# A change to a kernel

A Trainium2 kernel in raw Bass for eight cores. Each change is traced through the code before it is run; then its result is given, and at the end why.

## The inputs

From the reference program:

~~~python
kernel_name = 'mk_prb_d1_jaxref_1024_f3efc2'
def setup_inputs(seed: int = 0):
    np.random.seed(seed)
    _w = jnp.asarray
    def _L0_attn_setup():
        import jax, jax.numpy as jnp
        import numpy as np
        NUM_HEADS = 16
        DIM = 1024
        HARMONICS = 32
        B, L = (2, 2048)
        def holo_linear(x, basis, phase, amp):
            resonance = jnp.einsum('bli,hi->blh', x, basis)
            w = amp * jnp.cos(phase)
            return jnp.einsum('blh,oh->blo', resonance, w)
        key = jax.random.key(seed)
        ks = jax.random.split(key, 13)
        two_pi = 2.0 * np.pi
        def make_proj(k0, k1):
            basis = jax.random.normal(k0, (HARMONICS, DIM), dtype=jnp.float32)
            basis = basis / jnp.linalg.norm(basis, axis=1, keepdims=True)
            phase = jax.random.normal(k1, (DIM, HARMONICS), dtype=jnp.float32) * two_pi
            amp = jnp.ones((DIM, HARMONICS), dtype=jnp.float32) / HARMONICS
            return (basis, phase, amp)
        x = jax.random.normal(ks[0], (B, L, DIM), dtype=jnp.float32)
        bq, pq, aq = make_proj(ks[1], ks[2])
        bk, pk, ak = make_proj(ks[3], ks[4])
        bv, pv, av = make_proj(ks[5], ks[6])
        bo, po, ao = make_proj(ks[7], ks[8])
        return {'x': x, 'basis_q': bq, 'phase_q': pq, 'amp_q': aq, 'basis_k': bk, 'phase_k': pk, 'amp_k': ak, 'basis_v': bv, 'phase_v': pv, 'amp_v': av, 'basis_o': bo, 'phase_o': po, 'amp_o': ao}
    _L0_attn_in = _L0_attn_setup()
    def _L0_ffn_setup():
        import jax, jax.numpy as jnp
        import numpy as np
        B, S, D = (1, 2048, 1024)
        E, K, F = (8, 2, 1408)
        NS = 2
        SCALE = 2.5
        def _swiglu_mlp(x, wg, wu, wd):
            return jax.nn.silu(x @ wg) * (x @ wu) @ wd
        key = jax.random.key(seed)
        ks = jax.random.split(key, 8)
        s = 0.02
        return {'hidden_states': jax.random.normal(ks[0], (B, S, D), jnp.float32), 'gate_w': jax.random.normal(ks[1], (E, D), jnp.float32) * s, 'w_gate': jax.random.normal(ks[2], (E, D, F), jnp.float32) * s, 'w_up': jax.random.normal(ks[3], (E, D, F), jnp.float32) * s, 'w_down': jax.random.normal(ks[4], (E, F, D), jnp.float32) * s, 'sw_gate': jax.random.normal(ks[5], (D, F * NS), jnp.float32) * s, 'sw_up': jax.random.normal(ks[6], (D, F * NS), jnp.float32) * s, 'sw_down': jax.random.normal(ks[7], (F * NS, D), jnp.float32) * s}
    _L0_ffn_in = _L0_ffn_setup()
    _d = {
        "L0_attn_x": _L0_attn_in["x"],
        "L0_attn_basis_q": _L0_attn_in["basis_q"],
        "L0_attn_phase_q": _L0_attn_in["phase_q"],
        "L0_attn_amp_q": _L0_attn_in["amp_q"],
        "L0_attn_basis_k": _L0_attn_in["basis_k"],
        "L0_attn_phase_k": _L0_attn_in["phase_k"],
        "L0_attn_amp_k": _L0_attn_in["amp_k"],
        "L0_attn_basis_v": _L0_attn_in["basis_v"],
        "L0_attn_phase_v": _L0_attn_in["phase_v"],
        "L0_attn_amp_v": _L0_attn_in["amp_v"],
        "L0_attn_basis_o": _L0_attn_in["basis_o"],
        "L0_attn_phase_o": _L0_attn_in["phase_o"],
        "L0_attn_amp_o": _L0_attn_in["amp_o"],
        "L0_ffn_gate_w": _L0_ffn_in["gate_w"],
        "L0_ffn_w_gate": _L0_ffn_in["w_gate"],
        "L0_ffn_w_up": _L0_ffn_in["w_up"],
        "L0_ffn_w_down": _L0_ffn_in["w_down"],
        "L0_ffn_sw_gate": _L0_ffn_in["sw_gate"],
        "L0_ffn_sw_up": _L0_ffn_in["sw_up"],
        "L0_ffn_sw_down": _L0_ffn_in["sw_down"],
    }
    _x0 = _d["L0_attn_x"]
    _d["L0_attn_x"] = jax.random.normal(jax.random.fold_in(jax.random.key(seed), 1), (8, 2048, 1024), dtype=_x0.dtype)
    del _x0
    return _d
~~~

## The kernel

This version passes the check below. Parts that the changes do not touch are left out, as marked.

~~~python
import numpy as np
from contextlib import ExitStack
import concourse.bass as bass
import concourse.mybir as mybir
from concourse.bass_utils import run_bass_kernel_spmd
F32 = mybir.dt.float32
BF16 = mybir.dt.bfloat16
I32 = mybir.dt.int32
AF = mybir.ActivationFunctionType
ALU = mybir.AluOpType
AX = mybir.AxisListType.X
T = 2048
D = 1024
NC8 = 8
NT = 16
NTG = 4
NHEAD = 16
HARM = 32
E = 8
NFM = 11
# ... lines 21 to 24 left out
BIG = 100.0
EPS_LN = 1e-5
TWO_PI = 6.283185307179586
# ... lines 28 to 33 stand in the diff
SHORT = 32
SGRP = ((0, 384), (384, 384), (768, 384), (1152, 256))
WPIECES = 6
# ... lines 37 to 39 left out
NG = NHEAD // 4
KEYS = [(qb, g, kc) for qb in range(NTG) for g in range(NG) for kc in range(NT)]
NKEY = len(KEYS)
NSTEP = 2 * NKEY
NUNIT = NFS * NTG
# ... lines 45 to 49 left out
def blocks_done(s):
    def after(k):
        return max(0, min(4 * NUNIT, (k + 1 - FILL0) * 4 * NUNIT // (FILL1 - FILL0)))
    return after(s // 2)
def step_of(q):
    return min(s for s in range(NSTEP) if blocks_done(s) > q)
def units_at(s, part):
# ... lines 57 to 67 stand in the diff
    "dxa", "dxb", "t_dn", "v_o", "doa", "dob",
    "t_g", "t_u", "t_gt", "t_x0", "t_x1", "t_y", "a_si", "a_x0", "a_x1", "a_y",
    "v_g", "v_gt", "v_y", "d_g00", "d_g01", "d_g1", "d_g2", "g_scd",
    "dwg_first", "dwu_first", "dwd_first", "dwg_second", "dwu_second", "dwd_second", "d_cast",
    "dwg0", "dwg1", "dwu0", "dwu1", "dwd0", "dwd1",
) + tuple(f"d_gr{b}_{e}" for b in range(2) for e in range(8)) + tuple(f"d_sc_{e}" for e in range(8))
def build_nc():
    nc = bass.Bass("TRN2", target_bir_lowering=False)
    x_h = nc.dram_tensor("x", [T, D], F32, kind="ExternalInput")
    par_h = nc.dram_tensor("par", [128, NPAR], F32, kind="ExternalInput")
# ... lines 78 to 88 left out
    def sb(name, shape, dtype, stack, side=None):
        if side is None:
            return stack.enter_context(nc.sbuf_tensor(name, shape, dtype))
        return stack.enter_context(nc.sbuf_tensor(name, shape, dtype, side=side))
# ... lines 93 to 96 left out
    ident_f = sb("ident_f", [128, 128], F32, so)
    onesrow = sb("onesrow", [1, 128], BF16, so)
    epsln = sb("epsln", [128, 1], F32, so)
    bias128 = sb("bias128", [128, 1], F32, so)
# ... lines 101 to 105 left out
    tok_idx = sb("tok_idx", [128, 128], I32, so)
    ntile = sb("ntile", [128, 8], I32, so)
# ... lines 108 to 110 left out
    mark_s = sb("mark_s", [128, 4 * E + 2], F32, so)
    w_bd = sb("w_bd", [128, D], BF16, so)
    reso4 = sb("reso4", [128, T], BF16, so)
    st1 = ExitStack()
    w_bf = sb("w_bf", [128, 4 * 256], BF16, st1)
    w_am = sb("w_am", [32, 512], BF16, st1)
    basq = sb("basq", [128, NC8 * HARM], BF16, st1)
    bask4 = sb("bask4", [128, NC8 * 128], BF16, st1)
    baso4 = sb("baso4", [128, NC8 * 128], BF16, st1)
    rhs48 = sb("rhs48", [128, NC8 * 48], BF16, st1)
# ... lines 121 to 129 stand in the diff
    xnh_tm = [sb(f"xnh_tm{b}", [128, D], BF16, st1) for b in range(4)]
    xnl_tm = [sb(f"xnl_tm{b}", [128, D], BF16, st1) for b in range(2)]
    xnl_t = [sb(f"xnl_t{b}", [128, D], BF16, st1) for b in range(2)]
# ... lines 133 to 136 left out
    nbias = [sb(f"nbias{b}", [128, 1], F32, st1) for b in range(2)]
    resq = [sb(f"resq{b}", [HARM, 512], BF16, st1) for b in range(2)]
    colmax = sb("colmax", [128, 20], F32, st1)
# ... lines 140 to 146 stand in the diff
    mk1 = sb("mk1", [128, 128], F32, st1)
    mk2 = sb("mk2", [128, 128], F32, st1)
# ... lines 149 to 159 left out
    nrow_i = sb("nrow_i", [128, 8], I32, st1)
# ... lines 161 to 173 left out
    p_q = [pt(f"p_q{b}", [128, 512], F32, st1p) for b in range(2)]
    p_g8 = [pt(f"p_g8{b}", [128, 512], F32, st1p) for b in range(2)]
# ... lines 176 to 181 left out
    xnh_fm = sb("xnh_fm", [128, NC8 * T], BF16, st_x)
# ... lines 183 to 189 left out
    qp = sb("qp", [128, NG * T], BF16, st_a)
    resk4 = sb("resk4", [128, T], BF16, st_a)
# ... lines 192 to 200 left out
    p_s = [pt(f"p_s{b}", [128, 1024], F32, st2p) for b in range(2)]
# ... lines 202 to 243 left out
    def fm(th, c, tg):
        return th[:, c * T + tg * 512: c * T + tg * 512 + 512]
# ... lines 246 to 297 left out
    def slot_col(th, e, t, w=1):
        return th[:, (e * MT + t) * w:(e * MT + t + 1) * w]
    def weight_piece(e, j):
# ... lines 301 to 303 left out
        c0, c1 = dst
        to = (weg, weu, wed)[kind][b]
        w = D if kind == 2 else 1408
        return (to.ap()[:, c0 * w:c1 * w].rearrange("p (c f) -> p c f", c=c1 - c0),
                src.rearrange("(c p) f -> p c f", p=128))
    def weight_rows(e, j, tensors):
        kind = j // 2
        c0, c1 = ((0, 4), (4, 8), (0, 4), (4, 8), (0, 6), (6, NFM))[j]
        return kind, (c0, c1), tensors[kind][e, c0 * 128:c1 * 128, :]
    def weights_there(e):
# ... lines 314 to 319 stand in the diff
                mm = te.transpose(bank[:, c * 128:(c + 1) * 128], src[:, c * 128:(c + 1) * 128],
                                  ident_bf[:])
# ... lines 322 to 361 left out
        def expert(e):
# ... lines 363 to 437 left out
            def short_tile():
# ... lines 439 to 441 left out
                te.wait_ge(S["a_x1"], 15 * e + LAST)
# ... lines 443 to 501 left out
        def head_matrices():
            te.wait_ge(S["v_w"], 1)
# ... lines 504 to 520 left out
        def high_transposes(i):
            te.wait_ge(S["v_xnh"], i + 1)
            if i >= 2:
                te.wait_ge(S["a_fm"], i - 1)
# ... lines 525 to 528 left out
        def low_transposes(i):
            te.wait_ge(S["g_xnl"], i + 1)
            if i >= 2:
                te.wait_ge(S["a_xl"], i - 1)
# ... lines 533 to 536 left out
        def logits_and_v(i):
            te.wait_ge(S["a_fm"], i + 1)
            te.wait_ge(S["a_xl"], i + 1)
            if i >= 2:
                te.wait_ge(S["v_lg"], i - 1)
            elif i == 0:
                te.wait_ge(S["v_params"], 1)
            for c in range(NC8):
                te.matmul(p_g8[i % 2][:, 0:48], xnh_fm[:, c * T + i * 128:c * T + i * 128 + 128],
                          rhs48[:, c * 48:(c + 1) * 48], start=(c == 0), stop=False)
            for c in range(NC8):
                mm = te.matmul(p_g8[i % 2][:, 0:8], xnl_t[i % 2][:, c * 128:(c + 1) * 128],
                               rhs48[:, c * 48:c * 48 + 8], start=False, stop=(c == NC8 - 1))
            mm.then_inc(S["t_g8"], 1)
        def project_k(tg):
            te.wait_ge(S["a_fm"], 4 * tg + 4)
            if tg == 0:
# ... lines 554 to 561 stand in the diff
            te.wait_ge(S["a_fm"], 4 * tg + 4)
            if tg == 0:
# ... lines 564 to 571 stand in the diff
            te.wait_ge(S["a_rq"], tg + 1)
            for g in (2 * pair, 2 * pair + 1):
                if g == 0:
                    te.wait_ge(S["v_k"], tg + 1)
                elif g == 2:
                    te.wait_ge(S["a_qp"], 2 * tg + 1)
                elif g == 3:
                    te.wait_ge(S["v_qp"], 2 * tg + 1)
                te.matmul(p_q[g % 2][:, :], w_am[:, g * 128:(g + 1) * 128], resq[tg % 2][:, :],
                          start=True, stop=True).then_inc(S["t_qp"], 1)
        def tokens_done(j):
            if j == 4:
                head_matrices()
            if j >= 5 and j % 4 == 1:
                project_k(j // 4 - 1)
            elif j >= 6 and j % 4 == 2:
                project_q(j // 4 - 1)
            elif j >= 7 and j % 4 == 3:
                queries(j // 4 - 1, 0)
            elif j >= 8 and j % 4 == 0:
                queries(j // 4 - 2, 1)
        for i in range(NT):
            high_transposes(i)
            if i >= 1:
                low_transposes(i - 1)
            if i >= 3:
# ... lines 598 to 619 stand in the diff
            if s >= 2:
                te.wait_ge(S["a_exp"], s - 1)
            for j in range(2):
                r0 = 32 * (2 * pr + j)
                mm = te.matmul(p_s[pr][:, j * 512:(j + 1) * 512],
                               resk4[r0:r0 + 32, kc * 128:(kc + 1) * 128],
# ... lines 626 to 631 stand in the diff
            if kc == 0 and k >= NT:
                te.wait_ge(S["v_pv"], 2 * (k // NT))
            for bank, lhs in ((p_pv[0], resv[:, kc * HARM:(kc + 1) * HARM]),
                              (p_pv[1], ones_sq[:, 0:32])):
                for j in range(4):
                    mm = te.matmul(bank[32 * j:32 * j + 32, :], lhs,
# ... lines 638 to 640 left out
        def gate_up_block(q):
            m, part = q // 4, q % 4
            f, tg = m // NTG, m % NTG
            b, f0 = (f // 2) % 2, (f % 2) * 128
            if part == 1 and m in LS_UNITS:
                e = LS_UNITS.index(m)
                te.wait_ge(S["v_gl"], m)
                te.wait_ge(S["v_oh"], 2 * e + 2)
                for i in range(NT):
                    mm = te.matmul(p_f[1][:, 0:MT * NV], oh_p[:, i * 128:(i + 1) * 128],
                                   oh_v[:, i * MT * NV:(i + 1) * MT * NV],
                                   start=(i == 0), stop=(i == NT - 1))
                mm.then_inc(S["t_ls"], 1)
            if part == 0:
                if m % 8 == 0:
                    te.wait_ge(S[f"dws{b}"], 32 * (f // 4 + 1))
                if m >= 1:
                    te.wait_ge(S["v_h"], m)
                if m == RK_UNIT:
                    te.wait_ge(S["v_mask"], 1)
                    te.matmul(p_f[0][:, 0:128], triu[:], msk[:], start=True, stop=False)
                    te.matmul(p_f[0][:, 0:128], ones_sq[:], cum2[:, 0:128],
                              start=False, stop=True)
                    te.matmul(p_f[0][:, 128:136], ones_sq[:], cum2[:, 128:136],
                              start=True, stop=True).then_inc(S["t_rk"], 1)
                    te.wait_ge(S["v_rk"], 1)
            elif part == 2 and m in LS_UNITS:
                te.wait_ge(S["v_ls"], LS_UNITS.index(m) + 1)
            elif part == 2 and m >= 1:
                te.wait_ge(S["v_gl"], m)
            ws = ws_g if part < 2 else ws_u
            for c in range(4 * (part % 2), 4 * (part % 2) + 4):
                mm = te.matmul(p_f[part // 2][:, :],
                               ws[b][:, c * 256 + f0:c * 256 + f0 + 128], fm(xnh_fm, c, tg),
                               start=(c == 0), stop=(c == NC8 - 1))
            if part == 1:
# ... lines 677 to 688 stand in the diff
                te.wait_ge(S["v_pv"], 2 * NTG * NG)
            else:
                te.wait_ge(S["a_ro"], tg)
            te.wait_ge(S["v_rn"], NG * (tg + 1))
            for g in range(NG):
                mm = te.matmul(p_pv[0][:, :], gt4[:, g * 128:(g + 1) * 128],
                               qp[:, g * T + tg * 512:g * T + tg * 512 + 512],
                               start=(g == 0), stop=(g == NG - 1))
# ... lines 697 to 727 left out
    def vector_program(v, S):
        own = 0
        def chain(inst):
            nonlocal own
            own += 1
            inst.then_inc(S["v_self"], 1)
        v.wait_ge(S["g_iota"], 1)
# ... lines 735 to 739 left out
        v.memset(ones_sq[:], 1.0).then_inc(S["v_const"], 1)
        def expert(e):
            k0 = e * MT
            def tile(t):
                k = k0 + t
                def glu(blk):
# ... lines 746 to 751 left out
                    v.scalar_tensor_tensor(g_tm[k % 2][:, f0:f0 + fn], silu[n % 2][:, 0:fn],
                                           list_w[:, k:k + 1],
                                           p_u[n % 2][:, 0:fn],
                                           ALU.mult, ALU.mult).then_inc(S["v_g"], 1)
                def g_copy(blk, bank):
# ... lines 757 to 760 left out
                    v.tensor_copy(gT[k % 2][:, f0:f0 + fn], bank[:, 0:fn]).then_inc(S["v_gt"], 1)
# ... lines 762 to 768 left out
                if t >= 2:
                    v.wait_ge(S[f"d_sc_{e}"], 16 * (t - 1))
                elif e >= 1:
                    v.wait_ge(S["g_scd"], e)
                v.tensor_copy(y_sb[k % 2][:, 512:1024], p_y[1][:, :]).then_inc(S["v_y"], 1)
            def short_tile():
# ... lines 775 to 780 left out
                v.scalar_tensor_tensor(g_tm[k % 2][:, 0:384], silu[1][:, 0:384],
                                       w4[:, e:e + 1], p_u[1][:, 0:384],
                                       ALU.mult, ALU.mult).then_inc(S["v_g"], 3 * left)
# ... lines 784 to 787 left out
                v.wait_ge(S[f"d_sc_{e}"], 16 * (LAST - 1))
# ... lines 789 to 808 left out
        def rstd_nbias(i):
# ... lines 810 to 813 left out
            chain(v.reciprocal(rstd[b][:], std[b][:]))
            v.wait_ge(S["v_self"], own)
# ... lines 816 to 828 stand in the diff
                            ALU.mult).then_inc(S["v_w"], 1)
        def col(c0, n):
            return par[:, c0:c0 + NC8 * n].rearrange("p (c h) -> p c h", c=NC8)
        rhs_v = rhs48.ap().rearrange("p (c h) -> p c h", c=NC8)
        def bases(part):
            if part == 0:
                v.wait_ge(S["d_par"], 32)
                chain(v.tensor_copy(rhs_v[:, :, 0:8], col(C_GW, 8)))
                v.tensor_copy(rhs_v[:, :, 16:48], col(C_BV, HARM))
                v.wait_ge(S["v_self"], own)
                chain(v.tensor_tensor(gwd.ap().rearrange("p (c h) -> p c h", c=NC8), col(C_GW, 8),
                                      rhs_v[:, :, 0:8], ALU.subtract))
                v.wait_ge(S["v_self"], own)
                v.tensor_copy(rhs_v[:, :, 8:16],
                              gwd.ap().rearrange("p (c h) -> p c h", c=NC8)
                              ).then_inc(S["v_params"], 1)
                v.tensor_copy(basq[:], par[:, C_BQ:C_BQ + 256])
            else:
                dst, c0 = ((baso4, C_BO), (bask4, C_BK))[part - 1]
                v.tensor_copy(dst.ap().rearrange("p (c r h) -> p c r h", c=NC8, r=4),
                              bass.AP(par, c0, [[NPAR, 128], [HARM, NC8], [0, 4], [1, HARM]]))
        def matrices_out():
            v.wait_ge(S["t_m"], 2)
            v.tensor_copy(w_am[:], p_q[0][0:32, :]).then_inc(S["v_m"], 1)
            v.tensor_copy(gt4[:], p_q[1][:, :]).then_inc(S["v_m"], 1)
        def logits_out(i):
            v.wait_ge(S["t_g8"], i + 1)
            v.tensor_reduce(lg_all[:, i * 8:(i + 1) * 8],
                            bass.AP(p_g8[i % 2], 0, [[512, 128], [1, 8], [8, 2]]), AX, ALU.add)
            v.tensor_copy(resv[:, i * HARM:(i + 1) * HARM],
# ... lines 859 to 865 stand in the diff
        def query_out(tg, g):
# ... lines 867 to 881 stand in the diff
            if i >= 4:
                v.wait_ge(S["t_th"], i - 3)
# ... lines 884 to 886 left out
            v.tensor_scalar(xnh_tm[i % 4][:], x_tm[i % 4][:], rstd[i % 2][:], nbias[i % 2][:],
                            ALU.mult, ALU.add).then_inc(S["v_xnh"], 1)
            if i + 1 < NT:
                stats(i + 1)
            if i >= 8 and i % 4 == 0:
                query_out(i // 4 - 2, 1)
            if i >= 9 and i % 4 == 1:
                query_out(i // 4 - 2, 3)
            if i >= 4:
                logits_out(i - 4)
            if i + 1 < NT:
# ... lines 898 to 905 stand in the diff
            if i >= 6 and i % 4 == 2:
# ... lines 907 to 940 stand in the diff
        for a in range(4):
            chain(v.tensor_copy(w_bd[32 * a:32 * a + 32, a * 256:(a + 1) * 256],
                                w_bf[32 * a:32 * a + 32, 768:1024]))
        def route_shift():
            v.wait_ge(S["v_lg"], NT)
            chain(v.tensor_reduce(m16[:], v3(lg_all), AX, ALU.max))
            v.wait_ge(S["v_self"], own)
            v.tensor_tensor(v3(s_all), v3(lg_all), b3(m16), ALU.subtract).then_inc(S["v_sub"], 1)
        def route_first():
            v.wait_ge(S["a_exps"], 1)
            chain(v.tensor_reduce(z16[:], v3(s_all), AX, ALU.add))
# ... lines 952 to 954 left out
            chain(v.tensor_tensor(v3(s_all), v3(s_all), b3(z16), ALU.mult))
# ... lines 956 to 960 left out
            v.wait_ge(S["g_iota"], 2)
# ... lines 962 to 1021 left out
        def route_pieces():
            v.wait_ge(S["g_iota"], 6)
# ... lines 1024 to 1034 left out
        def route_slots():
            v.wait_ge(S["v_self"], own)
            v.wait_ge(S["g_iota"], 3)
# ... lines 1038 to 1057 left out
            v.tensor_copy(ntile[:], short_f[:, 0:8]).then_inc(S["v_nt"], 1)
# ... lines 1059 to 1070 left out
        def build_lists(e):
# ... lines 1072 to 1081 left out
            v.tensor_tensor(oh_v.ap().rearrange("p (i j v) -> p i j v", i=NT, j=MT),
# ... lines 1083 to 1085 left out
                            ALU.mult).then_inc(S["v_oh"], 1)
        def take_lists(e):
            v.wait_ge(S["t_ls"], e + 1)
            v.wait_ge(S["v_self"], own)
            v.tensor_copy(ls_f[:], p_f[1][:, 0:MT * NV]).then_inc(S["v_ls"], 1)
# ... lines 1091 to 1097 left out
            v.tensor_copy(tok_idx[:, e * MT:(e + 1) * MT], tok_f[:]).then_inc(S["v_idx"], 1)
            chain(v.tensor_tensor(w, w, got[:, :, 4], ALU.add))
        def swish(m):
# ... lines 1101 to 1104 left out
            v.scalar_tensor_tensor(hg[b][:], th[b][:], 1.0, p_f[0][:, :], ALU.add,
                                   ALU.mult).then_inc(S["v_h"], 1)
        def swiglu(m):
# ... lines 1108 to 1110 left out
            v.scalar_tensor_tensor(
# ... lines 1112 to 1114 left out
                ALU.mult).then_inc(S["v_gl"], 1)
# ... lines 1116 to 1127 left out
        def normalise(n):
# ... lines 1129 to 1131 left out
            v.tensor_tensor(qp[:, g * T + qb * 512:g * T + qb * 512 + 512], r_sb[:], rz[:],
                            ALU.mult).then_inc(S["v_rn"], 1)
# ... lines 1134 to 1175 left out
        for i in range(NT):
# ... lines 1177 to 1181 left out
            v.tensor_tensor(o4[b][:], x4[b][:], p_o[b][:, :], ALU.add).then_inc(S["v_o"], 1)
# ... lines 1183 to 1185 left out
    def scalar_program(s, S):
        def expert(e):
            k0 = e * MT
            def tile(t):
# ... lines 1190 to 1199 left out
                if t + 1 < MT:
# ... lines 1201 to 1203 left out
                    s.activation(xgT1[(t + 1) % 2][:], p_xt[:, :], AF.Copy).then_inc(S["a_x1"], 1)
                if t == 0 and e + 1 < E:
                    s.wait_ge(S["t_x0"], e + 2)
                    s.activation(xgT0[(e + 1) % 2][:], p_gt[:, :], AF.Copy).then_inc(S["a_x0"], 1)
                s.wait_ge(S["t_y"], 2 * k + 1)
                if t >= 2:
                    s.wait_ge(S[f"d_sc_{e}"], 16 * (t - 1))
                elif e >= 1:
                    s.wait_ge(S["g_scd"], e)
                s.activation(y_sb[k % 2][:, 0:512], p_y[0][:, :], AF.Copy).then_inc(S["a_y"], 1)
            def short_tile():
# ... lines 1215 to 1224 left out
                s.wait_ge(S[f"d_sc_{e}"], 16 * (LAST - 1))
                for h in (0, 1):
                    cp = s.activation(y_sb[k % 2][0:32, h * 256:(h + 1) * 256],
                                      p_y[0][32 * h:32 * h + 32, 0:256], AF.Copy)
                cp.then_inc(S["a_y"], left)
            def rest(n, asked):
                left = MT - n
                if asked == n and left >= 1:
                    s.activation(mark_s[:, 4 * e + 1:4 * e + 2], epsln[:],
                                 AF.Copy).then_inc(S["a_si"], 3 * left)
                    s.activation(mark_s[:, 4 * e + 2:4 * e + 3], epsln[:],
                                 AF.Copy).then_inc(S["a_y"], left)
                if asked == n and left >= 2:
                    s.activation(mark_s[:, 4 * e + 3:4 * e + 4], epsln[:],
                                 AF.Copy).then_inc(S["a_x1"], left - 1)
            return tile, short_tile, rest
# ... lines 1241 to 1247 stand in the diff
                         [:, :, i * 128:(i + 1) * 128],
                         p_th[i % 2].ap().rearrange("p (c t) -> p c t", c=NC8),
                         AF.Copy).then_inc(S["a_fm"], 1)
        def low_out(i):
# ... lines 1252 to 1254 left out
            s.activation(xnl_t[i % 2][:], p_tl[i % 2][:, :], AF.Copy).then_inc(S["a_xl"], 1)
        def projected_out(tg):
# ... lines 1257 to 1263 stand in the diff
                         AF.Copy).then_inc(S["a_qp"], 1)
        def std_dev(i):
# ... lines 1266 to 1268 left out
            s.activation(std[i % 2][:], mv[i % 2][:, 1:2], AF.Sqrt,
                         bias=epsln[:]).then_inc(S["a_sd"], 1)
        def query_step(j):
            if j >= 7 and j % 4 == 3:
                projected_out(j // 4 - 1)
            elif j >= 8 and j % 4 == 0:
# ... lines 1275 to 1280 stand in the diff
            if i >= 2:
                s.wait_ge(S["g_xnl"], i - 1)
            s.activation(xn_f[i % 2][:], x_tm[i % 4][:], AF.Identity, scale=rstd[i % 2][:],
                         bias=nbias[i % 2][:]).then_inc(S["a_xn"], 1)
            if i >= 1:
# ... lines 1286 to 1305 stand in the diff
            s.wait_ge(S["t_st"], k + 1)
            if k >= 4:
                s.wait_ge(S["t_pv"], k // 2 - 1)
            s.activation(p_sb[k % 4][:], p_s[k % 2][:, :], AF.Exp,
                         scale=0.125, bias=bias128[:]).then_inc(S["a_exp"], 1)
# ... lines 1311 to 1313 left out
            for m in units_at(k, 1):
# ... lines 1315 to 1317 left out
                s.activation(th[m % 2][:], p_f[0][:, :], AF.Tanh,
                             scale=0.5).then_inc(S["a_th"], 1)
        for tg in range(NTG):
            s.wait_ge(S["t_ro"], tg + 1)
            s.activation(reso4[:, tg * 512: tg * 512 + 512], p_pv[0][:, :],
                         AF.Copy).then_inc(S["a_ro"], 1)
        s.wait_ge(S["v_nt"], 1)
        load_counts(s, counts)
        s.wait_ge(S["t_x0"], 1)
        s.activation(xgT0[0][:], p_gt[:, :], AF.Copy).then_inc(S["a_x0"], 1)
        for e in range(E):
            expert_tiles(s, e, counts[e], *expert(e))
    def gpsimd_program(g, S):
        g.iota(iota2d[:, :], [[1, 128]], channel_multiplier=-1,
               allow_small_or_imprecise_dtypes=True).then_inc(S["g_iota"], 1)
        g.iota(v3(idxB_all), [[0, 16], [1, 8]], base=int(BIG), channel_multiplier=0,
               allow_small_or_imprecise_dtypes=True).then_inc(S["g_iota"], 1)
        g.iota(v3(tokid), [[128, 16], [0, 8]], channel_multiplier=1,
               allow_small_or_imprecise_dtypes=True).then_inc(S["g_iota"], 1)
        val = vals.ap().rearrange("p (i e v) -> p i e v", i=NT, e=E)
        g.iota(val[:, :, :, 0], [[0, NT], [0, E]], channel_multiplier=1,
               allow_small_or_imprecise_dtypes=True).then_inc(S["g_iota"], 1)
        g.iota(val[:, :, :, 1], [[1, NT], [0, E]], channel_multiplier=0,
               allow_small_or_imprecise_dtypes=True).then_inc(S["g_iota"], 1)
        g.iota(iota_p[:, :], [[1, 128]], channel_multiplier=0,
               allow_small_or_imprecise_dtypes=True).then_inc(S["g_iota"], 1)
# ... lines 1344 to 1350 left out
        def expert(e):
# ... lines 1352 to 1356 left out
            def tile(t):
# ... lines 1358 to 1374 left out
                if t >= 1:
                    g.wait_ge(S[f"d_sc_{e}"], 16 * t)
                g.indirect_dma_start(
                    out_h[:, :], bass.IndirectOffsetOnAxis(ap=slot_col(tok_idx, e, t), axis=0),
                    y_sb[k % 2][:, :], None, compute_op=ALU.add).then_inc(S[f"d_sc_{e}"], 16)
            def short_tile():
# ... lines 1381 to 1383 left out
                g.wait_ge(S[f"d_sc_{e}"], 16 * LAST)
                g.indirect_dma_start(
                    out_h[:, :], bass.IndirectOffsetOnAxis(
                        ap=tok_idx[0:SHORT, e * MT + LAST:e * MT + LAST + 1], axis=0),
                    y_sb[k % 2][0:SHORT, :], None,
                    compute_op=ALU.add).then_inc(S[f"d_sc_{e}"], 16)
            def rest(n, asked):
# ... lines 1391 to 1398 left out
                begun += [t + 2 for t in range(3, asked) if t + 2 < MT]
                for b in range(2):
# ... lines 1401 to 1408 stand in the diff
        def load_pair(p):
            b = p % 2
# ... lines 1411 to 1413 left out
                            ).then_inc(S[f"dws{b}"], 16)
        def load_down(dst, f0, f1):
# ... lines 1416 to 1440 stand in the diff
            if i >= 2:
                g.wait_ge(S["t_tl"], i - 1)
            g.tensor_tensor(xnl_tm[i % 2][:], xn_f[i % 2][:], xnh_tm[i % 4][:],
# ... lines 1444 to 1450 stand in the diff
            kind, _, src = weight_rows(e, j, (w_gate_h, w_up_h, w_down_h))
            _, _, dst = weight_rows(e, j, (wg_d, wu_d, wdn_d))
# ... lines 1453 to 1465 left out
        g.wait_ge(S["v_rn"], NTG * NG)
        g.wait_ge(S["t_ro"], NTG)
# ... lines 1468 to 1488 left out
    def sync_program(sy, S):
        sy.dma_start(par[:, C_PH:C_AM], par_h[:, C_PH:C_AM]).then_inc(S["d_ph"], 16)
        for i in range(2):
            sy.dma_start(x_tm[i][:, :], x_h[i * 128:(i + 1) * 128, :]).then_inc(S[f"dx{i}"], 16)
        for lo, hi in ((0, C_PH), (C_AM, NPAR)):
            sy.dma_start(par[:, lo:hi], par_h[:, lo:hi]).then_inc(S["d_par"], 16)
        for i in range(2, 4):
            sy.dma_start(x_tm[i][:, :], x_h[i * 128:(i + 1) * 128, :]).then_inc(S[f"dx{i}"], 16)
        for i in range(NT):
            sy.wait_ge(S["v_xnh"], i + 1)
            sy.dma_start(xn_d[i * 128:(i + 1) * 128, :], xnh_tm[i % 4][:, :]
                         ).then_inc(S[f"dxn{i % 4}"], 16)
            if i + 4 < NT:
                sy.wait_ge(S["a_xn"], i + 1)
                sy.dma_start(x_tm[i % 4][:, :], x_h[(i + 4) * 128:(i + 5) * 128, :]
                             ).then_inc(S[f"dx{i % 4}"], 16)
        sy.wait_ge(S["t_xu"], NUNIT)
# ... lines 1506 to 1508 left out
        for i in range(NT):
            b = i % 2
            sy.wait_ge(S["v_o"], i + 1)
            if i + 2 < NT:
                sy.dma_start(x4[b][:, :], x_h[(i + 2) * 128:(i + 3) * 128, :]
                             ).then_inc(S["dxa"] if b == 0 else S["dxb"], 16)
            sy.dma_start(out_h[i * 128:(i + 1) * 128, :], o4[b][:, :]
                         ).then_inc(S["doa"] if b == 0 else S["dob"], 16)
        sy.wait_ge(S["doa"], 16 * (NT // 2))
        sy.wait_ge(S["dob"], 16 * (NT // 2))
        sy.wait_ge(S["d_cast"], 16 * len(CASTS))
        for j in (4, 5):
            dst, src = weight_piece(1, j)
            sy.dma_start(dst, src).then_inc(S["dwd_second"], 16)
        for e in range(DIRECT, E):
            sy.wait_ge(S["t_y"], 2 * MT * (e - 1))
# ... lines 1525 to 1530 stand in the diff
            block.tensor(lambda te: tensor_program(te, S))
            block.vector(lambda v: vector_program(v, S))
            block.scalar(lambda s: scalar_program(s, S))
            block.gpsimd(lambda g: gpsimd_program(g, S))
            block.sync(lambda sy: sync_program(sy, S))
# ... lines 1536 to 1570 left out
~~~

## The check

Each version is built for the chip and then run in the instruction-level simulator with its race detector on. The run must end, and the outputs must be finite and agree with the reference within bounds. A version can fail by a data race, a semaphore race, a deadlock, NaN or inf, wrong values, a read of memory that it has not written, or a refusal by the build. The simulator fills memory that was never written with NaN and refuses most reads of bytes that still belong to an earlier tile.

## Change 1, to the kernel above

~~~diff
--- before.py
+++ after.py
@@ -28,6 +28,7 @@
 HALF_PI = 1.5707963267948966
 INV_2PI = 1.0 / TWO_PI
 PI_LO = 3.1415925
+ROUND = 12582912.0
 FBLK = ((0, 512), (512, 512), (1024, 384))
 MT = NT
 LAST = 4
@@ -57,11 +58,11 @@
     return [q // 4 for q in range(blocks_done(s - 1), blocks_done(s)) if q % 4 == part]
 C_BQ, C_BK, C_BV, C_BO, C_GW, C_PH, C_AM, NPAR = 0, 256, 512, 768, 1024, 1088, 2112, 3136
 SEM_NAMES = (
-    "g_iota", "d_par", "d_ph", "g_self", "v_turns", "g_cw", "v_self", "v_const", "a_sin", "v_params", "v_w",
+    "g_iota", "d_par", "d_ph", "v_cos", "v_self", "v_const", "a_sin", "v_params", "v_w",
     "t_m", "v_m", "dx0", "dx1", "dx2", "dx3", "v_bn", "a_sd", "v_nb", "a_xn", "v_xnh", "g_xnl",
     "dxn0", "dxn1", "dxn2", "dxn3",
     "t_th", "t_tl", "a_fm", "a_xl", "t_g8", "v_lg", "t_k", "v_k", "t_rq", "a_rq",
-    "t_qp", "a_qp", "v_qp", "g_cm", "v_cm", "t_cm", "v_mval", "t_bb", "v_bias",
+    "t_qp", "a_qp", "v_qp", "v_cm", "t_cm", "v_mval", "t_bb", "v_bias",
     "v_sub", "a_exps", "v_mask", "t_rk", "v_rk", "v_nt", "v_oh", "t_ls", "v_ls", "v_idx",
     "t_st", "a_exp", "t_pv", "v_pv", "v_rn", "t_ro", "a_ro",
     "dws0", "dws1", "dwd", "t_xg", "a_th", "v_h", "t_xu", "v_gl",
@@ -121,9 +122,7 @@
     par = sb("par_sb", [128, NPAR], F32, st1)
     iota2d = sb("iota2d", [128, 128], F32, st1)
     cw_t = sb("cw_t", [128, 1024], F32, st1)
-    cw_k = sb("cw_k", [128, 1024], I32, st1)
     cw_f = sb("cw_f", [128, 1024], F32, st1)
-    cw_y = sb("cw_y", [128, 1024], F32, st1)
     gwd = sb("gwd", [128, 64], F32, st1)
     x_tm = [sb(f"x_tm{b}", [128, D], F32, st1) for b in range(4)]
     xn_f = [sb(f"xn_f{b}", [128, D], F32, st1) for b in range(2)]
@@ -140,7 +139,7 @@
     cm2 = sb("cm2", [128, 2], F32, st1)
     mrow = sb("mrow", [1, 4], F32, st1)
     mval = sb("mval", [1, 1], BF16, st1)
-    sb("scratch_end", [128, 4352], BF16, st1)
+    sb("scratch_end", [128, 8448], BF16, st1)
     lg_all = sb("lg_all", [128, 128], F32, st1)
     s_all = sb("s_all", [128, 128], F32, st1)
     eq_all = sb("eq_all", [128, 128], F32, st1)
@@ -314,6 +313,7 @@
         return (("_first", "_second")[e], 32) if e < DIRECT else (str(e % 2), 32 * (e // 2))
     def wd_chunk(f):
         return (wd_a, f * D) if f < WDA else (wd_b, (f - WDA) * D)
+    last_q = (p_s[1][:, 0:512], p_s[1][:, 512:1024], p_q[0][:, :], p_q[1][:, :])
     def tensor_program(te, S):
         def x_transposes(bank, src, done):
             for c in range(NC8):
@@ -554,8 +554,10 @@
                 te.wait_ge(S["v_m"], 1)
             else:
                 te.wait_ge(S["a_qp"], 2 * tg)
+            key_products(tg, p_q[0][:, :])
+        def key_products(tg, bank):
             for c in range(NC8):
-                mm = te.matmul(p_q[0][:, :], bask4[:, c * 128:(c + 1) * 128], fm(xnh_fm, c, tg),
+                mm = te.matmul(bank, bask4[:, c * 128:(c + 1) * 128], fm(xnh_fm, c, tg),
                                start=(c == 0), stop=(c == NC8 - 1))
             mm.then_inc(S["t_k"], 1)
         def project_q(tg):
@@ -564,8 +566,10 @@
                 te.wait_ge(S["v_m"], 2)
             else:
                 te.wait_ge(S["v_qp"], 2 * tg)
+            query_products(tg, p_q[1][0:HARM, :])
+        def query_products(tg, bank):
             for c in range(NC8):
-                mm = te.matmul(p_q[1][0:HARM, :], basq[:, c * HARM:(c + 1) * HARM],
+                mm = te.matmul(bank, basq[:, c * HARM:(c + 1) * HARM],
                                fm(xnh_fm, c, tg), start=(c == 0), stop=(c == NC8 - 1))
             mm.then_inc(S["t_rq"], 1)
         def queries(tg, pair):
@@ -598,22 +602,29 @@
                 logits_and_v(i - 3)
             tokens_done(i)
         low_transposes(NT - 1)
-        tokens_done(NT)
-        project_k(NTG - 1)
-        project_q(NTG - 1)
-        for i in range(NT - 3, NT):
-            logits_and_v(i)
-        queries(NTG - 1, 0)
-        queries(NTG - 1, 1)
-        te.wait_ge(S["v_cm"], 1)
-        te.wait_ge(S["v_lg"], NT)
-        for k in range(2):
-            mm = te.transpose(p_g8[0][0:1, k * 128:(k + 1) * 128], cm2[:, k:k + 1], ident_f[:])
-        mm.then_inc(S["t_cm"], 1)
-        te.wait_ge(S["v_mval"], 1)
-        te.matmul(p_g8[0][:, 256:257], onesrow[:], mval[:],
-                  start=True, stop=True).then_inc(S["t_bb"], 1)
-        te.wait_ge(S["v_bias"], 1)
+        last = NTG - 1
+        te.wait_ge(S["a_fm"], NT)
+        query_products(last, p_s[0][0:HARM, 0:512])
+        for g in (2, 3):
+            te.wait_ge(S["a_qp"], 2 * (last - 1) + g - 1)
+            te.matmul(p_q[g % 2][:, :], w_am[:, g * 128:(g + 1) * 128], resq[(last - 1) % 2][:, :],
+                      start=True, stop=True).then_inc(S["t_qp"], 1)
+        logits_and_v(NT - 3)
+        def last_queries(g):
+            te.matmul(last_q[g], w_am[:, g * 128:(g + 1) * 128], resq[last % 2][:, :],
+                      start=True, stop=True).then_inc(S["t_qp"], 1)
+        te.wait_ge(S["a_rq"], NTG)
+        te.wait_ge(S["a_xl"], NT - 1)
+        last_queries(0)
+        te.wait_ge(S["a_xl"], NT)
+        last_queries(1)
+        key_products(last, p_s[0][:, 512:1024])
+        logits_and_v(NT - 2)
+        te.wait_ge(S["a_qp"], 2 * last + 1)
+        last_queries(2)
+        te.wait_ge(S["a_qp"], 2 * last + 2)
+        last_queries(3)
+        logits_and_v(NT - 1)
         def scores(s):
             qb, g, kc = KEYS[s // 2]
             pr = s % 2
@@ -626,6 +637,16 @@
                                qp[r0:r0 + 32, g * T + qb * 512:g * T + qb * 512 + 512],
                                start=True, stop=True)
             mm.then_inc(S["t_st"], 1)
+        def bound_rows():
+            te.wait_ge(S["v_cm"], 1)
+            te.wait_ge(S["a_qp"], 2 * (last - 1) + 2 * NG)
+            for k in range(2):
+                mm = te.transpose(p_q[0][0:1, k * 128:(k + 1) * 128], cm2[:, k:k + 1], ident_f[:])
+            mm.then_inc(S["t_cm"], 1)
+        def bound_spread():
+            te.wait_ge(S["v_mval"], 1)
+            te.matmul(p_q[0][:, 256:257], onesrow[:], mval[:],
+                      start=True, stop=True).then_inc(S["t_bb"], 1)
         def weighted_values(k):
             kc = KEYS[k][2]
             te.wait_ge(S["a_exp"], 2 * k + 2)
@@ -677,12 +698,24 @@
                 mm.then_inc(S["t_xg"], 1)
             elif part == 3:
                 mm.then_inc(S["t_xu"], 1)
+        te.wait_ge(S["v_lg"], NT - 1)
+        gate_up_block(0)
+        gate_up_block(1)
+        te.wait_ge(S["a_rq"], NTG)
+        te.wait_ge(S["v_k"], NTG)
+        scores(0)
+        te.wait_ge(S["v_lg"], NT)
+        bound_rows()
+        gate_up_block(2)
+        bound_spread()
+        gate_up_block(3)
+        scores(1)
         for s in range(NSTEP + 2):
-            if s < NSTEP:
+            if 2 <= s < NSTEP:
                 scores(s)
             if s % 2 == 1 and s >= 3:
                 weighted_values((s - 3) // 2)
-            for q in range(blocks_done(s - 1), blocks_done(s)):
+            for q in range(max(4, blocks_done(s - 1)), blocks_done(s)):
                 gate_up_block(q)
         for tg in range(NTG):
             if tg == 0:
@@ -816,13 +849,18 @@
             v.tensor_scalar(nbias[b][:], mv[b][:, 0:1], rstd[b][:], -1.0, ALU.mult,
                             ALU.mult).then_inc(S["v_nb"], 1)
         P = par[:, C_PH:C_PH + 1024]
-        def cos_turns():
+        def cos_phases():
             v.wait_ge(S["d_ph"], 16)
-            chain(v.tensor_scalar(cw_t[:], P, HALF_PI, INV_2PI, ALU.add, ALU.mult))
-            v.wait_ge(S["v_self"], own)
-            chain(v.tensor_copy(cw_k[:], cw_t[:]))
-            v.wait_ge(S["v_self"], own)
-            v.tensor_single_scalar(cw_f[:], cw_k[:], -TWO_PI, ALU.mult).then_inc(S["v_turns"], 1)
+            chain(v.tensor_single_scalar(cw_t[:], P, HALF_PI, ALU.add))
+            v.wait_ge(S["v_self"], own)
+            chain(v.tensor_scalar(cw_f[:], cw_t[:], INV_2PI, ROUND, ALU.mult, ALU.add))
+            v.wait_ge(S["v_self"], own)
+            chain(v.tensor_scalar(cw_f[:], cw_f[:], ROUND, -TWO_PI, ALU.subtract, ALU.mult))
+            v.wait_ge(S["v_self"], own)
+            chain(v.tensor_tensor(cw_t[:], cw_t[:], cw_f[:], ALU.add))
+            v.wait_ge(S["v_self"], own)
+            v.tensor_scalar(cw_t[:], cw_t[:], PI_LO, -PI_LO, ALU.min,
+                            ALU.max).then_inc(S["v_cos"], 1)
         def cos_weights():
             v.wait_ge(S["a_sin"], 1)
             v.tensor_tensor(w_bf[:], cw_f[:], par[:, C_AM:C_AM + 1024],
@@ -859,7 +897,8 @@
                           p_g8[i % 2][:, 16:48]).then_inc(S["v_lg"], 1)
         def keys_out(tg):
             v.wait_ge(S["t_k"], tg + 1)
-            v.tensor_copy(resk4[:, tg * 512:(tg + 1) * 512], p_q[0][:, :]).then_inc(S["v_k"], 1)
+            bank = p_q[0][:, :] if tg + 1 < NTG else p_s[0][:, 512:1024]
+            v.tensor_copy(resk4[:, tg * 512:(tg + 1) * 512], bank).then_inc(S["v_k"], 1)
             v.wait_ge(S["v_k"], tg + 1)
             chain(v.tensor_reduce(colmax[:, 16 + tg:17 + tg], resk4[:, tg * 512:(tg + 1) * 512],
                                   AX, ALU.max, apply_absolute_value=True))
@@ -867,15 +906,18 @@
             v.wait_ge(S["t_qp"], 4 * tg + g + 1)
             v.tensor_copy(qp[:, g * T + tg * 512:g * T + tg * 512 + 512],
                           p_q[g % 2][:, :]).then_inc(S["v_qp"], 1)
-        def query_max(tg, g):
-            if g % 2 == 0:
-                v.wait_ge(S["a_qp"], 2 * tg + g // 2 + 1)
+        def query_max(tg, pair):
+            if tg < NTG - 2:
+                v.wait_ge(S["a_qp"], 2 * tg + pair + 1)
+                v.wait_ge(S["v_qp"], 2 * tg + pair + 1)
             else:
-                v.wait_ge(S["v_qp"], 2 * tg + g // 2 + 1)
-            chain(v.tensor_reduce(colmax[:, 4 * tg + g:4 * tg + g + 1],
-                                  qp[:, g * T + tg * 512:g * T + tg * 512 + 512],
+                v.wait_ge(S["a_qp"], 2 * tg + 2 * pair + 2)
+            c0 = 4 * tg + 2 * pair
+            chain(v.tensor_reduce(colmax[:, c0:c0 + 2],
+                                  bass.AP(qp, 2 * pair * T + tg * 512,
+                                          [[NG * T, 128], [T, 2], [1, 512]]),
                                   AX, ALU.max, apply_absolute_value=True))
-        cos_turns()
+        cos_phases()
         stats(0)
         rstd_nbias(0)
         for i in range(NT):
@@ -898,8 +940,9 @@
                 rstd_nbias(i + 1)
             if i < 2:
                 bases(i)
+            elif i == 2:
+                cos_weights()
             elif i == 3:
-                cos_weights()
                 bases(2)
             elif i == 5:
                 matrices_out()
@@ -907,34 +950,33 @@
                 keys_out(i // 4 - 1)
             if i >= 10 and i % 4 == 2:
                 query_max(i // 4 - 2, 0)
+            if i >= 11 and i % 4 == 3:
                 query_max(i // 4 - 2, 1)
-            if i >= 11 and i % 4 == 3:
-                query_max(i // 4 - 2, 2)
-                query_max(i // 4 - 2, 3)
-        query_out(NTG - 2, 1)
+        def last_query_max(g):
+            v.wait_ge(S["t_qp"], 4 * (NTG - 1) + g + 1)
+            chain(v.tensor_reduce(colmax[:, 4 * (NTG - 1) + g:4 * (NTG - 1) + g + 1], last_q[g],
+                                  AX, ALU.max, apply_absolute_value=True))
         logits_out(NT - 4)
-        query_out(NTG - 2, 3)
-        for g in range(NG):
-            query_max(NTG - 2, g)
+        logits_out(NT - 3)
+        query_max(NTG - 2, 0)
+        last_query_max(0)
+        last_query_max(1)
+        query_max(NTG - 2, 1)
         keys_out(NTG - 1)
-        for i in range(NT - 3, NT):
-            logits_out(i)
-        query_out(NTG - 1, 1)
-        query_max(NTG - 1, 0)
-        query_out(NTG - 1, 3)
-        query_max(NTG - 1, 1)
-        query_max(NTG - 1, 2)
-        query_max(NTG - 1, 3)
+        logits_out(NT - 2)
+        last_query_max(2)
+        last_query_max(3)
+        logits_out(NT - 1)
         v.wait_ge(S["v_self"], own)
         chain(v.tensor_reduce(cm2[:, 0:1], colmax[:, 0:16], AX, ALU.max))
         v.tensor_reduce(cm2[:, 1:2], colmax[:, 16:20], AX, ALU.max).then_inc(S["v_cm"], 1)
         v.wait_ge(S["t_cm"], 1)
-        chain(v.tensor_reduce(mrow[:, 0:2], p_g8[0][0:1, 0:256].rearrange("p (k t) -> p k t", k=2),
+        chain(v.tensor_reduce(mrow[:, 0:2], p_q[0][0:1, 0:256].rearrange("p (k t) -> p k t", k=2),
                               AX, ALU.max))
         v.wait_ge(S["v_self"], own)
         v.tensor_tensor(mval[:], mrow[:, 0:1], mrow[:, 1:2], ALU.mult).then_inc(S["v_mval"], 1)
         v.wait_ge(S["t_bb"], 1)
-        v.tensor_single_scalar(bias128[:], p_g8[0][:, 256:257], -4.0,
+        v.tensor_single_scalar(bias128[:], p_q[0][:, 256:257], -4.0,
                                ALU.mult).then_inc(S["v_bias"], 1)
         chain(v.memset(w_bd[:], 0.0))
         v.wait_ge(S["v_self"], own)
@@ -1241,7 +1283,7 @@
         counts = count_registers(s)
         far_tiles(s, counts, expert)
         s.wait_ge(S["v_const"], 1)
-        s.activation(mark_s[:, 4 * E:4 * E + 1], epsln[:], AF.Sqrt)
+        s.activation(mark_s[:, 4 * E:4 * E + 1], epsln[:], AF.Sin)
         def high_out(i):
             s.wait_ge(S["t_th"], i + 1)
             s.activation(xnh_fm.ap().rearrange("p (c t) -> p c t", c=NC8)
@@ -1257,7 +1299,8 @@
             s.wait_ge(S["t_rq"], tg + 1)
             if tg >= 2:
                 s.wait_ge(S["t_qp"], 4 * (tg - 1))
-            s.activation(resq[tg % 2][:], p_q[1][0:HARM, :], AF.Copy).then_inc(S["a_rq"], 1)
+            bank = p_q[1][0:HARM, :] if tg + 1 < NTG else p_s[0][0:HARM, 0:512]
+            s.activation(resq[tg % 2][:], bank, AF.Copy).then_inc(S["a_rq"], 1)
         def query_out(tg, g):
             s.wait_ge(S["t_qp"], 4 * tg + g + 1)
             s.activation(qp[:, g * T + tg * 512:g * T + tg * 512 + 512], p_q[g % 2][:, :],
@@ -1275,6 +1318,8 @@
                 query_out(j // 4 - 2, 0)
             elif j >= 9 and j % 4 == 1:
                 query_out(j // 4 - 2, 2)
+        s.wait_ge(S["v_cos"], 1)
+        s.activation(cw_f[:], cw_t[:], AF.Sin, scale=-1.0).then_inc(S["a_sin"], 1)
         std_dev(0)
         for i in range(NT):
             s.wait_ge(S["v_nb"], i + 1)
@@ -1286,20 +1331,21 @@
                 high_out(i - 1)
             if i + 1 < NT:
                 std_dev(i + 1)
-            if i == 2:
-                s.wait_ge(S["g_cw"], 1)
-                s.activation(cw_f[:], cw_t[:], AF.Sin, scale=-1.0).then_inc(S["a_sin"], 1)
             query_step(i)
             if i >= 2:
                 low_out(i - 2)
         high_out(NT - 1)
-        query_step(NT)
+        query_out(NTG - 2, 0)
+        query_out(NTG - 2, 1)
         low_out(NT - 2)
-        query_step(NT + 1)
+        projected_out(NTG - 1)
         low_out(NT - 1)
-        projected_out(NTG - 1)
-        query_out(NTG - 1, 0)
-        query_out(NTG - 1, 2)
+        query_out(NTG - 2, 2)
+        query_out(NTG - 2, 3)
+        for g in range(NG):
+            s.wait_ge(S["t_qp"], 4 * (NTG - 1) + g + 1)
+            s.activation(qp[:, g * T + (NTG - 1) * 512:(g + 1) * T], last_q[g],
+                         AF.Copy).then_inc(S["a_qp"], 1)
         s.activation(mark_s[:, 4 * E + 1:4 * E + 2], epsln[:], AF.Exp)
         s.wait_ge(S["v_bias"], 1)
         for k in range(NSTEP):
@@ -1401,8 +1447,9 @@
                     ahead = len([t for t in begun if t % 2 == b])
                     if ahead:
                         g.wait_ge(S[f"d_gr{b}_{e}"], 16 * ahead)
-                g.wait_ge(S[f"d_sc_{e}"], 16 * n)
-                g.sem_inc(S["g_scd"], 1)
+                if e + 1 < E:
+                    g.wait_ge(S[f"d_sc_{e}"], 16 * n)
+                    g.sem_inc(S["g_scd"], 1)
             return tile, short_tile, rest
         counts = count_registers(g)
         far_tiles(g, counts, expert)
@@ -1416,25 +1463,6 @@
             g.dma_start(dst.rearrange("p (c f) -> p c f", c=f1 - f0),
                         sw_down_h[f0 * 128:f1 * 128, :].rearrange("(c p) f -> p c f", p=128)
                         ).then_inc(S["dwd"], 16)
-        own_g = 0
-        def link(inst):
-            nonlocal own_g
-            own_g += 1
-            inst.then_inc(S["g_self"], 1)
-        g.wait_ge(S["d_ph"], 16)
-        link(g.tensor_single_scalar(cw_y[:], par[:, C_PH:C_PH + 1024], HALF_PI, ALU.add))
-        g.wait_ge(S["g_self"], own_g)
-        g.wait_ge(S["v_turns"], 1)
-        link(g.tensor_tensor(cw_t[:], cw_f[:], cw_y[:], ALU.add))
-        g.wait_ge(S["g_self"], own_g)
-        link(g.tensor_scalar(cw_f[:], cw_t[:], PI_LO, -TWO_PI, ALU.is_gt, ALU.mult))
-        link(g.tensor_scalar(cw_y[:], cw_t[:], -PI_LO, TWO_PI, ALU.is_lt, ALU.mult))
-        g.wait_ge(S["g_self"], own_g)
-        link(g.tensor_tensor(cw_t[:], cw_t[:], cw_f[:], ALU.add))
-        g.wait_ge(S["g_self"], own_g)
-        link(g.tensor_tensor(cw_t[:], cw_t[:], cw_y[:], ALU.add))
-        g.wait_ge(S["g_self"], own_g)
-        g.tensor_scalar(cw_t[:], cw_t[:], PI_LO, -PI_LO, ALU.min, ALU.max).then_inc(S["g_cw"], 1)
         for i in range(NT):
             g.wait_ge(S["v_xnh"], i + 1)
             g.wait_ge(S["a_xn"], i + 1)
@@ -1444,7 +1472,7 @@
                             ALU.subtract).then_inc(S["g_xnl"], 1)
             if i == 6:
                 load_pair(0)
-            elif i == 9:
+            elif i == 7:
                 load_pair(1)
         def cast_piece(n):
             e, j = CASTS[n]
@@ -1525,6 +1553,32 @@
             for j in range(WPIECES):
                 dst, src = weight_piece(e, j)
                 sy.dma_start(dst, src).then_inc(S[f"dw{'gud'[j // 2]}{e % 2}"], 16)
+        sy.wait_ge(S["v_nt"], 1)
+        tiles = sy.alloc_register("nt_last_sync")
+        sy.reg_load(tiles, ntile[0:1, E - 1:E])
+        sy.br_cmp(tiles, LAST, "over_four", "to_four", "IS_GT")
+        nc.switch_bb("over_four")
+        sy.br_cmp(tiles, LAST + 1, "over_five", "five", "IS_GT")
+        nc.switch_bb("over_five")
+        sy.br_cmp(tiles, SHORT - 1, "five", "full_six", "IS_GT")
+        nc.switch_bb("full_six")
+        for t in range(LAST + 2, MT + 1):
+            sy.wait_ge(S[f"d_sc_{E - 1}"], 16 * t)
+            if t < MT:
+                sy.br_cmp(tiles, t, f"more{t}", "written", "IS_GT")
+                nc.switch_bb(f"more{t}")
+        sy.br("written")
+        nc.switch_bb("to_four")
+        for t in range(1, LAST):
+            sy.wait_ge(S[f"d_sc_{E - 1}"], 16 * t)
+            sy.br_cmp(tiles, t, f"more{t}", "written", "IS_GT")
+            nc.switch_bb(f"more{t}")
+        sy.wait_ge(S[f"d_sc_{E - 1}"], 16 * LAST)
+        sy.br("written")
+        nc.switch_bb("five")
+        sy.wait_ge(S[f"d_sc_{E - 1}"], 16 * (LAST + 1))
+        sy.br("written")
+        nc.switch_bb("written")
     with ExitStack() as st_sem:
         S = {nm: st_sem.enter_context(nc.semaphore(nm)) for nm in SEM_NAMES}
         with nc.Block() as block:
~~~

### Trace

1. The hunks, in order.
- `ROUND` = 1.5·2^23 is added. `g_self`, `v_turns`, `g_cw`, `g_cm` are dropped and `v_cos` is added.
- `cw_k` and `cw_y` are removed and `scratch_end` grows.
- `last_q` names both halves of `p_s[1]`, plus `p_q[0]` and `p_q[1]`.
- `key_products` and `query_products` take a bank.
- The TensorE tail is reordered: group 3 goes through `p_s[0]`, `p_s[1]` and `p_q`.
- `bound_rows` and `bound_spread` move from `p_g8[0]` to `p_q[0]`.
- `gate_up_block(0..3)`, `scores(0)` and `scores(1)` are hoisted, and the `v_bias` wait on TensorE is removed.
- `cos_phases` runs on VectorE. `keys_out(3)` reads `p_s[0][:, 512:1024]`. `query_max` works in pairs. The VectorE tail is reordered.
- ScalarE: Sin warm-up, `projected_out(3)` from `p_s[0]`, earlier Sin, all eight tail query copies.
- GpSimd: no `g_scd` for e=7, cosine block removed, `load_pair(1)` at i=7.
- Sync: a branch tree that waits on `d_sc_7`.

2. SBUF. Removed: 2·4096 = 8192 bytes. Added: (8448−4352)·2 = 8192 bytes. Offsets after `scratch_end` are unchanged.

3. Cosine. t = P+π/2. t/2π + ROUND is stored in fp32, which rounds it to an integer. Subtracting ROUND and multiplying by −2π is then added to t, and the result is clamped to ±PI_LO. Each step has a `v_self` wait. Sin waits on `v_cos` ≥ 1 before overwriting `cw_f`, and `cos_weights` waits on `a_sin`. `scale=-1.0` is the same as before. ScalarE now waits on `v_cos` before `std_dev(0)`, and `cos_phases` needs only `d_ph`, so there is no cycle.

4. PSUM aliasing. `p_s[0]` is written right after `a_fm` ≥ 16. `p_s[1]` is written after `a_xl` ≥ 15 for the first half and ≥ 16 for the second. `p_f[0]` is written after `v_lg` ≥ 15 and `p_f[1]` after `v_lg` ≥ 16. These waits fit this layout: `p_s[0]` over `p_th[0..1]`, `p_s[1]` over `p_tl[0..1]`, `p_f` over `p_g8[0..1]`, and `p_pv` over `p_q`. The allocation lines are left out, so the aliasing is not judged.

5. `a_qp` count. In the loop, j=8,9 give 1,2 (group 0) and j=12,13 give 3,4 (group 1). The tail gives group 2 as g0→5, g1→6, g2→7, g3→8, and group 3 as 9..12.

`t_qp` count: group 2 pair 0 at j=15 gives 9,10. Pair 1 gives 11,12. The last queries give 13..16.

6. TensorE tail waits.
- Group 2 g=2 waits on 2·2+2−1 = 5, which means `p_q[0]` has been emptied of g0. g=3 waits on 6, which means `p_q[1]` has been emptied of g1.
- `last_queries(2)` waits on 7 and `last_queries(3)` waits on 8, the copies of g2 and g3.
- `projected_out(3)` waits on `t_rq` ≥ 4 and `t_qp` ≥ 8 before writing `resq[1]`, whose group 1 readers are counts 5..8.
- `query_max(2,0)` waits on 4+0+2 = 6 and `query_max(2,1)` waits on 8.
- For tg<2, the waits on both `a_qp` and `v_qp` cover the pair.

All of these are correct.

7. Deadlock in the tail. ScalarE `low_out(14)` needs transposes already issued in the loop. `projected_out(3)` needs `query_products(3)`, which needs only `a_fm` ≥ 16. `query_out(2,2)` needs `t_qp` ≥ 11, which TensorE issues after `a_qp` ≥ 5. `logits_and_v(13)` needs `v_lg` ≥ 12, from loop trip 15. `logits_and_v(15)` needs `v_lg` ≥ 14, from `logits_out(13)`, which sits early in the VectorE tail. `last_query_max(2)` needs `t_qp` ≥ 15, issued before `logits_and_v(15)`. No cycle is found.

8. Who reads `last_q[g]`? Two engines now read it, released by the same count:
- VectorE: `v.wait_ge(S["t_qp"], 4 * (NTG - 1) + g + 1)`, then `tensor_reduce(..., last_q[g], ...)`.
- ScalarE: `s.wait_ge(S["t_qp"], 4 * (NTG - 1) + g + 1)`, then `s.activation(qp[...], last_q[g], AF.Copy)`.

Does anything order them for g=0 (`p_s[1][:, 0:512]`)? VectorE has just waited on `a_qp` ≥ 6 in `query_max(2,0)`, but the ScalarE copy of g=0 is increment 9. ScalarE waits on no VectorE semaphore in that loop; its last one is `v_nb` in trip 15, which comes earlier. The pair is unordered.

For g=2 and g=3, VectorE has seen `a_qp` ≥ 8 only, while the copies are increments 11 and 12. When `t_qp` reaches 15, both engines can be parked on that same count and start together on `p_q[0]`, over all 128 partitions.

The Trainium skill, PSUM — Partial Sum Buffer, states that two engines on one bank and quadrant collide, that a ScalarE read against a VectorE read is included, and that the colliding readers get wrong data. The old code read each `p_q` result with one engine only, and took the maxima from `qp` in SBUF. This is a new, unordered bank conflict on four banks.

9. `scores(0)` overwrites both banks of `p_s[0]`. It waits on `a_rq` ≥ 4 and `v_k` ≥ 4, which cover both readers. It reads `qp` group 0, g=0, written at `a_qp` = 1, already seen by TensorE. It reads `resk4` under `v_k`. This closes.

10. `scores(1)` overwrites `p_s[1]`. `bound_rows` waited on `a_qp` ≥ 4+8 = 12, covering ScalarE. It also waited on `v_cm` ≥ 1, which follows `v_self` ≥ own, covering every `last_query_max`. The same two waits free `p_q[0]` for the transposes. `bound_spread` waits on `v_mval`, which follows the read of columns 0:256.

11. The removed `v_bias` wait. If `p_pv[0]` lies over `p_q[0]`, `weighted_values(0)` waits on `a_exp` ≥ 2, and ScalarE waits on `v_bias` before the first Exp, so the order holds through that chain. `qp` columns written by VectorE for groups 0 and 1 are covered by `v_qp` ≥ 4 in `project_q(2)`. `w_am`, `basq` and `bask4` were seen earlier.

12. Hoisted `gate_up_block`. Unit m=0 waits on `dws0` ≥ 32, and `load_pair(0)` at i=6 supplies it. Part 2 with m=0 has no wait unless 0 is in `LS_UNITS`. If 0 were in `LS_UNITS` or equal to `RK_UNIT`, routing would be needed before `v_bias`; those constants are left out. `max(4, ...)` stops a repeat of blocks 0..3. The buffers that `load_pair(1)` fills at i=7 are declared in lines left out.

13. Sync tail. `g_scd` is waited on only up to e=7, and increments for e=0..6 supply 7. The block names `more1..3` and `more6..15` are distinct. The counts 16·t mirror one scatter per tile, with the short code ≥ 32 mapped to five scatters. The encoding of `ntile` is left out, so a mismatch cannot be shown.

14. Weighing. No write-against-read hazard remains open in the printed lines. The one open fault is step 8: ScalarE and VectorE read the same PSUM banks with no semaphore between them, on every schedule. It is met in the attention prologue, before the sync branches and the expert phase. The uncertainty is whether the detector counts a read against a read on one bank as a conflict; if it does not, the version likely passes. The forecast is a PSUM bank conflict on `last_q`.

Verdict before the run: it fails with a data race (chance of passing: 35 in 100).

### Result

The version failed with a data race.

~~~text
PsumBankConflict: PSUM bank conflict (core 0): DVE READ(p_s1) and the earlier Activation READ(p_s1) both use PSUM bank 2, partitions 0-31, and nothing orders them: the earlier instruction is Activation instruction #79 and engine DVE is only synchronized with Activation instructions through #75.
Prior Instruction I-33159 : ACT Activation out=[dt.bfloat16@qp_set+1536:[[8192, 128], [1, 512]]] in=[dt.float32@p_s1_set:[[1024, 128], [1, 512]], 0, 1, 0] func=ActivationFunctionType.Copy  update:S[a_qp]++1
Current Instruction I-28995 : DVE TensorReduce out=[dt.float32@colmax_set+12:[[20, 128], [1, 1]]] in=[dt.float32@p_s1_set:[[1024, 128], [1, 512]]] op=AluOpType.max axis=AxisListType.X apply_absolute_value=True  update:S[v_self]++1
~~~

## Trying a fix

Step 8 found it: Activation #79 is the g=0 copy of `last_q[0]` out of `p_s1`, `a_qp` increment 9; DVE's `tensor_reduce` into `colmax` column 12 has seen Activation only through #75. Each `last_query_max(g)` needs `a_qp` ≥ 9+g, which mends all four banks.

~~~diff
--- before.py
+++ after.py
@@ -955,4 +955,5 @@
         def last_query_max(g):
             v.wait_ge(S["t_qp"], 4 * (NTG - 1) + g + 1)
+            v.wait_ge(S["a_qp"], 2 * (NTG - 2) + NG + g + 1)
             chain(v.tensor_reduce(colmax[:, 4 * (NTG - 1) + g:4 * (NTG - 1) + g + 1], last_q[g],
                                   AX, ALU.max, apply_absolute_value=True))
~~~

The new count is 9, 10, 11, 12 for g = 0 to 3, so each VectorE read follows the ScalarE copy of its bank. Those copies wait only on `t_qp` 13 to 16, which need `v_lg` ≥ 13 at most, supplied before the first maximum; no cycle arises. `bound_rows` still waits for both readers. What remains is a fault hidden in left-out lines: the hoisted blocks, the earlier `load_pair(1)` or the sync branches. Chance of passing: 82 in 100.

The patched version passed the check.

The run confirms that `a_qp` ≥ 9+g orders the two readers and deadlocks nothing in the simulator; the patched version was not run on a chip. The patch cures the fault. It gives up the overlap of VectorE's maximum with ScalarE's copy of the same bank and keeps the rest of the change. ScalarE's copies could wait for VectorE's maxima instead. Hunks such as the earlier `load_pair(1)` were not tested alone.

## Why change 1 failed

The deciding rule is in the Trainium skill, PSUM — Partial Sum Buffer: two engines on one bank and quadrant collide, reads against reads included. Waiting on the same `t_qp` count orders each reader after TensorE, not against the other. Before the change one engine alone read each query result in PSUM, and VectorE took the maxima from `qp`. A chip would be harmed when the reads overlap: status 1004 and wrong data for the readers.

The trace in hindsight. The forecast before the first run was right. Step 8 decided it, and the counts of steps 5, 6 and 10 that it rests on hold. The result settles step 14's doubt: a read against a read on one bank counts as a conflict. Step 4's aliasing, the `p_pv` remark in step 11, step 12's `LS_UNITS` and `RK_UNIT`, and step 13's `ntile` encoding rested on left-out lines; the patched version keeps that code, which clears it in the simulator and for these inputs only. The run stopped at the conflict for g=0, so those for g=1 to 3 were not reported; the patched version orders them too.

To carry over. When a change lets a second engine read a PSUM bank that another engine reads, check that a semaphore orders the two readers wherever they touch the same 32-partition quadrant of that bank, the same columns or not; both waiting on the producer's count orders neither against the other, and reads collide too.
